# A change to a kernel

A Trainium2 kernel in raw Bass. Each change is traced through the code before it is run; then its result is given, and at the end why.

## The inputs

From the reference program:

~~~python
kernel_name = 'mk_dlrm_tower_d1_rec_r8_a82cc0'
~~~

The reference program's inputs, by name, type and shape:

~~~text
r_dense_features: float32 [2048, 128]
ids: int32 [2048, 26]
tbl_0: float32 [1000, 128]
tbl_1: float32 [1000, 128]
tbl_2: float32 [12500, 128]
tbl_3: float32 [1250, 128]
tbl_4: float32 [125000, 128]
tbl_5: float32 [1250, 128]
tbl_6: float32 [1250, 128]
tbl_7: float32 [1000, 128]
tbl_8: float32 [12500, 128]
tbl_9: float32 [1000, 128]
tbl_10: float32 [12500, 128]
tbl_11: float32 [1000, 128]
tbl_12: float32 [12500, 128]
tbl_13: float32 [1000, 128]
tbl_14: float32 [1000, 128]
tbl_15: float32 [12500, 128]
tbl_16: float32 [1000, 128]
tbl_17: float32 [12500, 128]
tbl_18: float32 [1000, 128]
tbl_19: float32 [1000, 128]
tbl_20: float32 [12500, 128]
tbl_21: float32 [1250, 128]
tbl_22: float32 [12500, 128]
tbl_23: float32 [1000, 128]
tbl_24: float32 [1000, 128]
tbl_25: float32 [1000, 128]
W_top1: float32 [607, 512]
b_top1: float32 [512]
W_top2: float32 [512, 256]
b_top2: float32 [256]
W_top3: float32 [256, 1]
~~~

## The kernel

This version passes the check below.

~~~python
from contextlib import ExitStack
import concourse.bass as bass
from concourse import mybir
F32 = mybir.dt.float32
F32R = mybir.dt.float32r
I32 = mybir.dt.int32
U32 = mybir.dt.uint32
ALU = mybir.AluOpType
ACT = mybir.ActivationFunctionType
P = 128
BATCH = 2048
D = 128
NF = 26
GROUP = 256
NGROUP = BATCH // GROUP
TILES = GROUP // P
NJ, NP = 4, 64
NQ = NP // TILES
SLOTS = NF + 1
ROWS = NJ * SLOTS - 1
VOCAB = [1000, 1000, 12500, 1250, 125000, 1250, 1250, 1000, 12500, 1000, 12500, 1000, 12500,
         1000, 1000, 12500, 1000, 12500, 1000, 1000, 12500, 1250, 12500, 1000, 1000, 1000]
NX = 7
SMALL = 1000
VC = 8
VP = SMALL // VC
PICKED = [f for f in range(NF) if VOCAB[f] == SMALL][:NX]
GATHERED = [f for f in range(NF) if f not in PICKED]
NG = len(GATHERED)
ORDER = GATHERED + PICKED
NPAIR = NF * (NF + 1) // 2
PCH = [(c, min(P, NPAIR - c)) for c in range(0, NPAIR, P)]
OFF = [s * NF - s * (s - 1) // 2 for s in range(NF)]
H1, H2 = 512, 256
M1, M2 = H1 // P, H2 // P
RING = 3
STAGE = 3
HALF = (NX + 1) // 2
TRUNS = [(s, min(4, NG + 1 - s)) for s in range(0, NG + 1, 4)]
TUNITS = [(t, s, n) for t in range(TILES) for s, n in TRUNS]
GUNITS = NP // 4
GTUNITS = [list(range(f, min(f + 4, NF))) for f in range(0, NF, 4)]
PICK_UNITS = [list(range(k, min(k + 2, NX))) for k in range(0, NX, 2)]
FILL = {"G": [0], "L1X": [], "GT": [1, 2], "ZT": [3, 4], "L1": [5], "L2": [6]}
NT = len(TRUNS)
T_FILL = {"L1": range(NT // 2), "L2": range(NT // 2, NT)}
PROLOGUE_T = [range(0), range(0), range(0, 2), range(2, 3), range(3, 4), range(4, NT), range(0)]
LATE = 5
MIDDLE = 2
E0, E1, G0, G1, T0, T1, H0, H1B = range(8)
BANK = {("PICK", u): (E0, E1)[u % 2] for u in range(len(PICK_UNITS))}
BANK |= {("T", u): (T0, T1, G0, G1)[u % 4] for u in range(NT)}
BANK |= {("G", u): (T0, T1, G0, G1)[u % 4] for u in range(GUNITS)}
BANK |= {("T", u): (E0, E1, H0, H1B)[(u - NT) % 4] for u in range(NT, 2 * NT)}
BANK |= {("GT", u): (T0, T1, G0, G1)[u % 4] for u in range(len(GTUNITS))}
BANK |= {("ZT", 0): G1, ("ZT", 1): T0, ("L1", 0): H0, ("L1", 1): H1B, ("L2", 0): H0, ("L2", 1): H1B, ("L3", 0): H0}
USES = list(BANK)
AHEAD = (GUNITS // TILES - 2, GUNITS // TILES - 2)
BEFORE = {use: sum(BANK[o] == BANK[use] for o in USES[:n]) for n, use in enumerate(USES)}
PER_GROUP = [sum(BANK[o] == b for o in USES) for b in range(8)]
FULL_BEFORE = {use: sum(BANK[o] == BANK[use] and o[0] != "PICK" for o in USES[:n]) for n, use in enumerate(USES)}
FULL_PER_GROUP = [sum(BANK[o] == b and o[0] != "PICK" for o in USES) for b in range(8)]
def gram_steps(units):
    steps = []
    for u in units:
        steps += [(v, j) for v, j in ((u, 3), (u - 1, 1), (u, 2), (u - 1, 0)) if v in units]
    return steps + [(units[-1], 1), (units[-1], 0)]
GRAM_STEPS = [gram_steps(range(n)) + gram_steps(range(n, GUNITS)) for n in AHEAD]
def build(nc, dense, idx, rows, gathered_tables, picked_tables, w1p, w1a, w1b, b1, w2, b2, w3,
          ident_in, vid_in, y):
    with ExitStack() as ctx:
        def sb(name, shape, dt=F32):
            return ctx.enter_context(nc.sbuf_tensor(name, shape, dt))
        def sem(name):
            return ctx.enter_context(nc.semaphore(name))
        idx_sb = [sb(f"idx{h}", [P, TILES, NG], U32) for h in (0, 1)]
        dense_sb = [sb(f"dense{h}", [P, TILES, D]) for h in (0, 1)]
        rows_sb = [sb(f"rows{q}", [P, HALF, GROUP], I32) for q in (0, 1)]
        E = sb("E", [P, 2 * TILES, NG, D])
        ET = sb("ET", [P, NP, NJ, SLOTS])
        shared = sb("shared", [P, max(STAGE * VC * D, NP * NF + BATCH)])
        raw = shared[:, 0:STAGE * VC * D].rearrange("p (n m) -> p n m", n=STAGE)
        G = shared[0:ROWS, 0:NP * NF].rearrange("q (p f) -> q p f", p=NP)
        Z = shared[0:NP, NP * NF:NP * NF + NJ * NPAIR].rearrange("p (j m) -> p j m", j=NJ)
        y_row = shared[NP:NP + 1, NP * NF:NP * NF + BATCH]
        table_hi = sb("table_hi", [P, NX, VC * D], F32R)
        table_lo = sb("table_lo", [P, NX, VC * D], F32R)
        onehot = sb("onehot", [P, RING, VC, GROUP], F32R)
        zT_hi = sb("zT_hi", [P, len(PCH), GROUP], F32R)
        zT_lo = sb("zT_lo", [P, len(PCH), GROUP], F32R)
        xT_hi = sb("xT_hi", [P, GROUP], F32R)
        xT_lo = sb("xT_lo", [P, GROUP], F32R)
        h1T = sb("h1T", [P, M1, GROUP])
        h2T = sb("h2T", [P, M2, GROUP])
        ident = sb("ident", [P, P])
        vid = sb("vid", [P, VC])
        w1p_hi = sb("w1p_hi", [P, len(PCH), H1], F32R)
        w1p_lo = sb("w1p_lo", [P, len(PCH), H1], F32R)
        w1d_hi = sb("w1d_hi", [P, H1], F32R)
        w1d_lo = sb("w1d_lo", [P, H1], F32R)
        w1_raw = E[:, 2 * TILES - 1, :, :].rearrange("p a b -> p (a b)")
        w1p_raw = w1_raw[:, 0:len(PCH) * H1].rearrange("p (c m) -> p c m", c=len(PCH))
        w1a_raw = w1_raw[:, 3 * H1:4 * H1]
        w1b_raw = h1T[:, 0:2, :].rearrange("p a b -> p (a b)")
        w2_sb = sb("w2_sb", [P, M1, H2])
        w3_sb = sb("w3_sb", [P, M2])
        b1_sb = sb("b1_sb", [P, M1])
        b2_sb = sb("b2_sb", [P, M2])
        bank = [ctx.enter_context(nc.psum_tensor(f"bank_{n}", [P, 512], F32))
                for n in ("E0", "E1", "G0", "G1", "T0", "T1", "H0", "H1")]
        consts_loaded = sem("consts_loaded")
        weights_loaded = sem("weights_loaded")
        w1_loaded = sem("w1_loaded")
        idx_loaded = [sem(f"idx_loaded{h}") for h in (0, 1)]
        dense_loaded = [sem(f"dense_loaded{h}") for h in (0, 1)]
        rows_loaded = [sem(f"rows_loaded{q}") for q in (0, 1)]
        raw_loaded = [sem(f"raw_loaded{n}") for n in range(STAGE)]
        gathered = [[sem(f"gathered{n}_{k}") for k in range(len(TRUNS))] for n in range(2 * TILES)]
        hi_ready = sem("hi_ready")
        lo_ready = sem("lo_ready")
        w1d_sum = sem("w1d_sum")
        w1_hi_ready = sem("w1_hi_ready")
        w1_ready = sem("w1_ready")
        z_hi_ready = sem("z_hi_ready")
        x_lo_ready = sem("x_lo_ready")
        onehot_ready = sem("onehot_ready")
        onehot_used = sem("onehot_used")
        bank_full = [sem(f"bank_full{b}") for b in range(8)]
        bank_empty = [sem(f"bank_empty{b}") for b in range(8)]
        pe_turns = sem("pe_turns")
        pool_turns = sem("pool_turns")
        block_copied = sem("block_copied")
        y_ready = sem("y_ready")
        y_stored = sem("y_stored")
        block = ctx.enter_context(nc.Block())
        def wait_empty(eng, use, i, h):
            b = BANK[use]
            eng.wait_ge(bank_empty[b], i * (2 * PER_GROUP[b]) + (h * PER_GROUP[b] + BEFORE[use] + 1))
        def wait_copied(eng, uses, i, h):
            for use in {BANK[u]: u for u in uses}.values():
                b = BANK[use]
                eng.wait_ge(bank_empty[b], i * (2 * PER_GROUP[b]) + (h * PER_GROUP[b] + BEFORE[use] + 2))
        def wait_full(eng, use, i, h):
            b = BANK[use]
            n = FULL_PER_GROUP[b]
            eng.wait_ge(bank_full[b], i * (2 * n) + (h * n + FULL_BEFORE[use] + 1))
        def picked(i, h, k):
            return i * (2 * NX) + (h * NX + k + 1)
        def blocks_until(h, step):
            return sum(j > 0 for _, j in GRAM_STEPS[h][:GRAM_STEPS[h].index(step) + 1])
        def group_no(i, h):
            return i * 2 + h
        def et_slots(tile, s, n):
            return ET[:, NQ * tile:NQ * (tile + 1), :, s:s + n].rearrange("d q j f -> d f j q")
        @block.sync
        def _(sync):
            def load_gather_inputs(i, h):
                g = group_no(i, h)
                sync.dma_start(idx_sb[h][:, :, :],
                               idx[bass.ds(g * TILES, TILES), :, :].rearrange("t p f -> p t f")
                               ).then_inc(idx_loaded[h], 16)
                sync.dma_start(dense_sb[h][:, :, :],
                               dense[bass.ds(g * TILES, TILES), :, :].rearrange("t p d -> p t d")
                               ).then_inc(dense_loaded[h], 16)
            def load_rows(i, h, first=False):
                for q in (0, 1):
                    tables = range(q * HALF, min((q + 1) * HALF, NX))
                    if not first:
                        sync.wait_ge(onehot_ready, picked(i, h - 1, tables[-1]))
                    src = rows[:, tables[0]:tables[-1] + 1, bass.ds(group_no(i, h) * GROUP, GROUP)]
                    sync.dma_start(rows_sb[q][:, 0:len(tables), :], src.to_broadcast([P, len(tables), GROUP])
                                   ).then_inc(rows_loaded[q], 16)
            def load_raw(n):
                if n >= STAGE:
                    sync.wait_ge(lo_ready, n - STAGE + 1)
                src = picked_tables[n].rearrange("(p c) d -> p (c d)", c=VC)
                for a, b in ((0, 112), (112, VP)):
                    sync.dma_start(raw[a:b, n % STAGE, :], src[a:b, :]).then_inc(raw_loaded[n % STAGE], 16)
            load_gather_inputs(0, 0)
            load_raw(0)
            load_rows(0, 0, first=True)
            load_raw(1)
            load_raw(2)
            load_gather_inputs(0, 1)
            for n in range(3, NX):
                load_raw(n)
            load_rows(0, 1)
            with sync.Fori(1, NGROUP // 2) as i:
                for h in (0, 1):
                    wait_full(sync, ("T", len(TUNITS) - 1), i - 1, h)
                    load_gather_inputs(i, h)
                    load_rows(i, h)
            sync.wait_ge(y_ready, 1)
            sync.dma_start(y.rearrange("(a s) -> a s", a=1), y_row).then_inc(y_stored, 16)
            sync.wait_ge(y_stored, 16)
        @block.gpsimd
        def _(pool):
            with pool.Fori(0, NGROUP // 2) as i:
                for h in (0, 1):
                    pool.wait_ge(idx_loaded[h], i * 16 + 16)
                    pool.sem_inc(pool_turns, 1)
                    for t in range(TILES):
                        if (h, t) == (1, TILES - 1):
                            pool.wait_ge(w1_ready, 1)
                        for run, (s, n) in enumerate(TRUNS):
                            for table in range(max(s, 1) - 1, s + n - 1):
                                pool.indirect_dma_start(
                                    out=E[:, h * TILES + t, table, :], out_offset=None,
                                    in_=gathered_tables[table],
                                    in_offset=bass.IndirectOffsetOnAxis(ap=idx_sb[h][:, t, table:table + 1], axis=0),
                                ).then_inc(gathered[h * TILES + t][run], 16)
        @block.tensor
        def _(pe):
            def pick(k, i, h, first=False):
                use = ("PICK", k // 2)
                pe.wait_ge(onehot_ready, picked(i, h, k))
                if k % 2 == 0 and not first:
                    wait_empty(pe, use, i, h)
                for c in range(VC):
                    for part in (table_hi, table_lo):
                        last = nc.tensor.matmul(
                            bank[BANK[use]][:, (k % 2) * GROUP:(k % 2 + 1) * GROUP],
                            part[0:VP, k, c * D:(c + 1) * D], onehot[0:VP, k % RING, c, :],
                            start=(c == 0 and part is table_hi), stop=(c == VC - 1 and part is table_lo))
                last.then_inc(onehot_used, 1)
            def fill(stage, i, h, more):
                if more:
                    for k in FILL[stage]:
                        pick(k, i, h + 1)
                    transpose_rows(T_FILL.get(stage, ()), i, h + 1)
            def transpose_rows(units, i, h):
                i, h = (i + 1, 0) if h == 2 else (i, h)
                for u in units:
                    t, s, n = TUNITS[u]
                    if s == 0:
                        pe.wait_ge(dense_loaded[h], i * 16 + 16)
                    tables = n - (s == 0)
                    pe.wait_ge(gathered[h * TILES + t][s // 4], i * (16 * tables) + 16 * tables)
                    wait_empty(pe, ("T", u), i, h)
                    b = BANK["T", u]
                    for k in range(n):
                        src = dense_sb[h][:, t, :] if s + k == 0 else E[:, h * TILES + t, s + k - 1, :]
                        last = nc.tensor.transpose(bank[b][:, k * P:(k + 1) * P], src, ident[:, :])
                    last.then_inc(bank_full[b], 1)
            def gram(units, i, h):
                for u in units:
                    t, first = divmod(u, GUNITS // TILES)
                    if u == 0:
                        wait_copied(pe, [("PICK", n) for n in range(len(PICK_UNITS))], i, h)
                    if first == 0:
                        wait_copied(pe, [("T", n) for n, unit in enumerate(TUNITS) if unit[0] == t], i, h)
                    b = BANK["G", u]
                    wait_empty(pe, ("G", u), i, h)
                    for k in range(4):
                        p = 4 * u + k
                        last = nc.tensor.matmul(
                            bank[b][0:ROWS, k * NJ * NF:(k + 1) * NJ * NF].rearrange("m (j f) -> m j f", j=NJ),
                            ET[:, p, :, :].rearrange("d j s -> d (j s)")[:, 1:], ET[:, p, :, 0:NF],
                            start=True, stop=True)
                    last.then_inc(bank_full[b], 1)
            def l1_out(m):
                return bank[BANK["L1", m // 2]][:, (m % 2) * GROUP:(m % 2 + 1) * GROUP]
            def group(i, h, more=True):
                gram(range(AHEAD[h]), i, h)
                transpose_rows(range(NT, 2 * NT), i, h)
                gram(range(AHEAD[h], GUNITS), i, h)
                fill("G", i, h, more)
                pe.wait_ge(weights_loaded, 16 * 4)
                pe.wait_ge(w1_ready, 1)
                pe.wait_ge(x_lo_ready, i * 2 + (h + 1))
                for u in (0, 1):
                    wait_empty(pe, ("L1", u), i, h)
                    for m in (2 * u, 2 * u + 1):
                        for n, (w, x) in enumerate(((w1d_hi, xT_hi), (w1d_hi, xT_lo), (w1d_lo, xT_hi))):
                            nc.tensor.matmul(l1_out(m), w[:, m * P:(m + 1) * P], x[:, :],
                                             start=(m % 2 == 0 and n == 0), stop=False)
                fill("L1X", i, h, more)
                wait_copied(pe, [("G", u) for u in range(GUNITS)], i, h)
                for u, slots in enumerate(GTUNITS):
                    b = BANK["GT", u]
                    wait_empty(pe, ("GT", u), i, h)
                    pe.sem_inc(pe_turns, 1)
                    for k, s in enumerate(slots):
                        last = nc.tensor.transpose(bank[b][0:NP, k * NJ * SLOTS:k * NJ * SLOTS + ROWS],
                                                   G[:, :, s], ident[0:ROWS, 0:ROWS])
                    last.then_inc(bank_full[b], 1)
                fill("GT", i, h, more)
                wait_copied(pe, [("GT", u) for u in range(len(GTUNITS))], i, h)
                pe.sem_inc(pe_turns, 1)
                for u, chunks in ((0, (0, 1)), (1, (2,))):
                    b = BANK["ZT", u]
                    for c in chunks:
                        c0, n = PCH[c]
                        for j in range(NJ):
                            col = (c - chunks[0]) * GROUP + j * NP
                            last = nc.tensor.transpose(bank[b][0:n, col:col + NP],
                                                       Z[:, j, c0:c0 + n], ident[0:NP, 0:NP])
                    last.then_inc(bank_full[b], 1)
                fill("ZT", i, h, more)
                pe.wait_ge(z_hi_ready, i * 4 + (2 * h + 1))
                for m in range(M1):
                    cols = slice(m * P, (m + 1) * P)
                    for c, (c0, n) in enumerate(PCH):
                        if (m, c) == (0, 2):
                            pe.wait_ge(z_hi_ready, i * 4 + (2 * h + 2))
                        for w in (w1p_hi, w1p_lo):
                            nc.tensor.matmul(l1_out(m), w[0:n, c, cols], zT_hi[0:n, c, :], start=False, stop=False)
                    if m == 0:
                        wait_copied(pe, [("ZT", 0), ("ZT", 1)], i, h)
                    for c, (c0, n) in enumerate(PCH):
                        last = nc.tensor.matmul(l1_out(m), w1p_hi[0:n, c, cols], zT_lo[0:n, c, :], start=False,
                                                stop=(m % 2 == 1 and c == len(PCH) - 1))
                    if m % 2:
                        last.then_inc(bank_full[BANK["L1", m // 2]], 1)
                fill("L1", i, h, more)
                for u in range(M2):
                    b = BANK["L2", u]
                    for c in range(M1):
                        if u == 0 and c % 2 == 0:
                            wait_copied(pe, [("L1", c // 2)], i, h)
                        last = nc.tensor.matmul(bank[b][:, 0:GROUP], w2_sb[:, c, u * P:(u + 1) * P], h1T[:, c, :],
                                                start=(c == 0), stop=(c == M1 - 1))
                    last.then_inc(bank_full[b], 1)
                fill("L2", i, h, more)
                b = BANK["L3", 0]
                for c in range(M2):
                    wait_copied(pe, [("L2", c)], i, h)
                    last = nc.tensor.matmul(bank[b][0:1, 0:GROUP], w3_sb[:, c:c + 1], h2T[:, c, :],
                                            start=(c == 0), stop=(c == M2 - 1))
                last.then_inc(bank_full[b], 1)
            for k in range(NX):
                pe.wait_ge(lo_ready, k + 1)
                pick(k, 0, 0, first=(k // 2 < 2))
                if k == 0:
                    pe.wait_ge(consts_loaded, 16 * 2)
                transpose_rows(PROLOGUE_T[k], 0, 0)
            with pe.Fori(0, NGROUP // 2 - 1) as i:
                group(i, 0)
                group(i, 1)
            group(NGROUP // 2 - 1, 0)
            group(NGROUP // 2 - 1, 1, more=False)
        @block.scalar
        def _(act):
            def copy_rows(units, i, h):
                i, h = (i + 1, 0) if h == 2 else (i, h)
                for u in units:
                    if TUNITS[u][1] // 4 % 2:
                        continue
                    t, s, n = TUNITS[u]
                    b = BANK["T", u]
                    wait_full(act, ("T", u), i, h)
                    if s == 0:
                        nc.scalar.activation(xT_hi[:, :].rearrange("d (j t q) -> d j t q", j=NJ, t=TILES)[:, :, t, :],
                                             bank[b][:, 0:P].rearrange("d (j q) -> d j q", j=NJ), ACT.Copy)
                    nc.scalar.activation(et_slots(t, s, n),
                                         bank[b][:, 0:n * P].rearrange("d (f j q) -> d f j q", f=n, j=NJ),
                                         ACT.Copy).then_inc(bank_empty[b], 1)
            def copy_picked(unit, i, h):
                ks = PICK_UNITS[unit]
                b = BANK["PICK", unit]
                act.wait_ge(onehot_used, picked(i, h, ks[-1]))
                s, n = NG + 1 + ks[0], len(ks)
                nc.scalar.activation(ET[:, :, :, s:s + n].rearrange("d p j f -> d f j p"),
                                     bank[b][:, 0:n * GROUP].rearrange("d (f j p) -> d f j p", f=n, j=NJ),
                                     ACT.Copy).then_inc(bank_empty[b], 1)
            def fill(stage, i, h, more):
                if more:
                    for unit, ks in enumerate(PICK_UNITS):
                        if ks[-1] in FILL[stage]:
                            copy_picked(unit, i, h + 1)
                    copy_rows(T_FILL.get(stage, ()), i, h + 1)
            def copy_gram(units, i, h):
                for u, j in gram_steps(units):
                    b = BANK["G", u]
                    rows = SLOTS * j + NF
                    src = bank[b][0:rows, 0:4 * NJ * NF].rearrange("m (k j f) -> m k j f", k=4, j=NJ)
                    if j == NJ - 1:
                        wait_full(act, ("G", u), i, h)
                    else:
                        act.wait_ge(block_copied, i * (2 * (NJ - 1) * GUNITS)
                                    + (h * (NJ - 1) * GUNITS + blocks_until(h, (u, j + 1))))
                    nc.scalar.activation(G[0:rows, 4 * u:4 * u + 4, :], src[:, :, j, :],
                                         ACT.Copy).then_inc(block_copied if j else bank_empty[b], 1)
            def group(i, h, more=True):
                copy_gram(range(AHEAD[h]), i, h)
                copy_rows(range(NT, 2 * NT), i, h)
                copy_gram(range(AHEAD[h], GUNITS), i, h)
                fill("G", i, h, more)
                fill("L1X", i, h, more)
                for u, slots in enumerate(GTUNITS):
                    b = BANK["GT", u]
                    wait_full(act, ("GT", u), i, h)
                    for k, s in enumerate(slots):
                        src = bank[b][0:NP, k * NJ * SLOTS:(k + 1) * NJ * SLOTS].rearrange("p (j f) -> p j f", j=NJ)
                        last = nc.scalar.activation(Z[:, :, OFF[s]:OFF[s] + NF - s], src[:, :, s:NF], ACT.Copy)
                    last.then_inc(bank_empty[b], 1)
                fill("GT", i, h, more)
                wait_full(act, ("ZT", 0), i, h)
                nc.scalar.activation(zT_hi[:, 0:2, :], bank[BANK["ZT", 0]][:, :].rearrange("m (c s) -> m c s", c=2),
                                     ACT.Copy).then_inc(z_hi_ready, 1)
                wait_full(act, ("ZT", 1), i, h)
                n = PCH[2][1]
                nc.scalar.activation(zT_hi[0:n, 2, :], bank[BANK["ZT", 1]][0:n, 0:GROUP], ACT.Copy
                                     ).then_inc(z_hi_ready, 1)
                fill("ZT", i, h, more)
                b = BANK["L1", 0]
                wait_full(act, ("L1", 0), i, h)
                for m in (0, 1):
                    last = nc.scalar.activation(h1T[:, m, :], bank[b][:, m * GROUP:(m + 1) * GROUP], ACT.Relu,
                                                bias=b1_sb[:, m:m + 1])
                last.then_inc(bank_empty[b], 1)
                fill("L1", i, h, more)
                b = BANK["L2", 0]
                wait_full(act, ("L2", 0), i, h)
                nc.scalar.activation(h2T[:, 0, :], bank[b][:, 0:GROUP], ACT.Relu,
                                     bias=b2_sb[:, 0:1]).then_inc(bank_empty[b], 1)
                fill("L2", i, h, more)
                b = BANK["L3", 0]
                wait_full(act, ("L3", 0), i, h)
                out = y_row[:, bass.ds(group_no(i, h) * GROUP, GROUP)]
                nc.scalar.activation(out.rearrange("a (t j q) -> a j t q", t=TILES, j=NJ),
                                     bank[b][0:1, 0:GROUP].rearrange("a (j t q) -> a j t q", j=NJ, t=TILES),
                                     ACT.Copy).then_inc(bank_empty[b], 1)
            act.dma_start(vid[:, :], vid_in).then_inc(consts_loaded, 16)
            act.dma_start(ident[:, :], ident_in).then_inc(consts_loaded, 16)
            for b in range(8):
                act.sem_inc(bank_empty[b], 1)
            act.dma_start(b1_sb[:, :], b1).then_inc(weights_loaded, 16)
            act.dma_start(b2_sb[:, :], b2).then_inc(weights_loaded, 16)
            act.dma_start(w3_sb[:, :], w3).then_inc(weights_loaded, 16)
            for n in range(NX):
                act.wait_ge(raw_loaded[n % STAGE], 32 * (n // STAGE + 1))
                nc.scalar.activation(table_hi[0:VP, n, :], raw[0:VP, n % STAGE, :], ACT.Copy).then_inc(hi_ready, 1)
                if n == 1:
                    act.dma_start(w1p_raw[:, 0:2, :], w1p[0:2 * P, :].rearrange("(c p) m -> p c m", p=P)
                                  ).then_inc(w1_loaded, 16)
                    act.dma_start(w1p_raw[0:PCH[2][1], 2, :], w1p[2 * P:NPAIR, :]).then_inc(w1_loaded, 16)
                    act.dma_start(w1a_raw, w1a).then_inc(w1_loaded, 16)
                    act.dma_start(w1b_raw, w1b).then_inc(w1_loaded, 16)
                    act.dma_start(w2_sb[:, :, :], w2.rearrange("(c p) m -> p c m", p=P)).then_inc(weights_loaded, 16)
                if n == NX - 2:
                    act.wait_ge(w1_loaded, 16 * 4)
                    nc.scalar.activation(w1p_hi[:, 0:2, :], w1p_raw[:, 0:2, :], ACT.Copy).then_inc(w1_hi_ready, 1)
                    nc.scalar.activation(w1p_hi[0:PCH[2][1], 2, :], w1p_raw[0:PCH[2][1], 2, :], ACT.Copy
                                         ).then_inc(w1_hi_ready, 1)
                for unit, ks in enumerate(PICK_UNITS):
                    if ks[-1] == n - 1:
                        copy_picked(unit, 0, 0)
                if n > 0:
                    copy_rows(PROLOGUE_T[n - 1], 0, 0)
            copy_picked(len(PICK_UNITS) - 1, 0, 0)
            copy_rows(PROLOGUE_T[NX - 1], 0, 0)
            act.wait_ge(w1d_sum, 1)
            nc.scalar.activation(w1d_hi[:, :], w1a_raw, ACT.Copy).then_inc(w1_hi_ready, 1)
            with act.Fori(0, NGROUP // 2 - 1) as i:
                group(i, 0)
                group(i, 1)
            group(NGROUP // 2 - 1, 0)
            group(NGROUP // 2 - 1, 1, more=False)
            wait_copied(act, [("L3", 0)], NGROUP // 2 - 1, 1)
            act.sem_inc(y_ready, 1)
        @block.vector
        def _(dve):
            def make_onehot(k, i, h, first=False):
                q = k // HALF
                if k % HALF == 0:
                    dve.wait_ge(rows_loaded[q], i * 32 + 16 * (h + 1))
                if k >= RING:
                    dve.wait_ge(onehot_used, picked(i, h, k - RING))
                elif not first:
                    dve.wait_ge(onehot_used, picked(i, h - 1, k + RING if k + RING < NX else k))
                for c in range(VC):
                    last = nc.vector.tensor_scalar(onehot[0:VP, k % RING, c, :], rows_sb[q][0:VP, k % HALF, :],
                                                   vid[0:VP, c:c + 1], None, op0=ALU.is_equal)
                last.then_inc(onehot_ready, 1)
            def copy_rows(units, i, h):
                i, h = (i + 1, 0) if h == 2 else (i, h)
                for u in units:
                    if TUNITS[u][1] // 4 % 2 == 0:
                        continue
                    t, s, n = TUNITS[u]
                    b = BANK["T", u]
                    wait_full(dve, ("T", u), i, h)
                    nc.vector.tensor_copy(et_slots(t, s, n),
                                          bank[b][:, 0:n * P].rearrange("d (f j q) -> d f j q", f=n, j=NJ)
                                          ).then_inc(bank_empty[b], 1)
            def group(i, h, more=True):
                if more:
                    for k in range(MIDDLE):
                        make_onehot(k, i, h + 1)
                copy_rows(range(NT, 2 * NT), i, h)
                wait_copied(dve, [("T", u) for u, (_, s, _) in enumerate(TUNITS) if s == 0], i, h)
                nc.vector.tensor_tensor(xT_lo[:, :].rearrange("d (j p) -> d j p", j=NJ),
                                        ET[:, :, :, 0].rearrange("d p j -> d j p"),
                                        xT_hi[:, :].bitcast(F32).rearrange("d (j p) -> d j p", j=NJ),
                                        op=ALU.subtract).then_inc(x_lo_ready, 1)
                if more:
                    for k in range(MIDDLE, LATE):
                        make_onehot(k, i, h + 1)
                for u, (c0, c1, n) in enumerate(((0, 2, P), (2, 3, PCH[2][1]))):
                    b = BANK["ZT", u]
                    dve.wait_ge(z_hi_ready, i * 4 + (2 * h + u + 1))
                    nc.vector.tensor_tensor(zT_lo[0:n, c0:c1, :],
                                            bank[b][0:n, 0:(c1 - c0) * GROUP].rearrange("m (c s) -> m c s", c=c1 - c0),
                                            zT_hi[0:n, c0:c1, :].bitcast(F32),
                                            op=ALU.subtract).then_inc(bank_empty[b], 1)
                if more:
                    for k in range(LATE, NX):
                        make_onehot(k, i, h + 1)
                b = BANK["L1", 1]
                wait_full(dve, ("L1", 1), i, h)
                for m in (2, 3):
                    last = nc.vector.tensor_scalar(h1T[:, m, :], bank[b][:, (m - 2) * GROUP:(m - 1) * GROUP],
                                                   b1_sb[:, m:m + 1], 0.0, op0=ALU.add, op1=ALU.max)
                last.then_inc(bank_empty[b], 1)
                if more:
                    copy_rows(T_FILL["L1"], i, h + 1)
                b = BANK["L2", 1]
                wait_full(dve, ("L2", 1), i, h)
                nc.vector.tensor_scalar(h2T[:, 1, :], bank[b][:, 0:GROUP], b2_sb[:, 1:2], 0.0,
                                        op0=ALU.add, op1=ALU.max).then_inc(bank_empty[b], 1)
                if more:
                    copy_rows(T_FILL["L2"], i, h + 1)
            dve.wait_ge(consts_loaded, 32)
            for n in range(NX):
                make_onehot(n, 0, 0, first=True)
                dve.wait_ge(hi_ready, n + 1)
                nc.vector.tensor_tensor(table_lo[0:VP, n, :], raw[0:VP, n % STAGE, :],
                                        table_hi[0:VP, n, :].bitcast(F32), op=ALU.subtract).then_inc(lo_ready, 1)
                if n > 0:
                    copy_rows(PROLOGUE_T[n - 1], 0, 0)
            copy_rows(PROLOGUE_T[NX - 1], 0, 0)
            dve.wait_ge(w1_loaded, 16 * 4)
            nc.vector.tensor_tensor(w1a_raw, w1a_raw, w1b_raw, op=ALU.add).then_inc(w1d_sum, 1)
            dve.wait_ge(w1_hi_ready, 2)
            nc.vector.tensor_tensor(w1p_lo[:, 0:2, :], w1p_raw[:, 0:2, :], w1p_hi[:, 0:2, :].bitcast(F32),
                                    op=ALU.subtract)
            m = PCH[2][1]
            nc.vector.tensor_tensor(w1p_lo[0:m, 2, :], w1p_raw[0:m, 2, :], w1p_hi[0:m, 2, :].bitcast(F32),
                                    op=ALU.subtract)
            dve.wait_ge(w1_hi_ready, 3)
            nc.vector.tensor_tensor(w1d_lo[:, :], w1a_raw, w1d_hi[:, :].bitcast(F32),
                                    op=ALU.subtract).then_inc(w1_ready, 1)
            with dve.Fori(0, NGROUP // 2 - 1) as i:
                group(i, 0)
                group(i, 1)
            group(NGROUP // 2 - 1, 0)
            group(NGROUP // 2 - 1, 1, more=False)
def _pair_row(a, b):
    f, g = min(a, b), max(a, b)
    return D + NF + f * (2 * NF - f - 1) // 2 + g - f - 1
def kernel(**inputs):
    import numpy as np
    import concourse.bacc as bacc
    from concourse.bass_utils import run_bass_kernel_spmd
    ids = np.ascontiguousarray(inputs["ids"])
    w1 = np.ascontiguousarray(inputs["W_top1"])
    order = [D + f for f in ORDER]
    for a in range(NF):
        order += [_pair_row(ORDER[a], ORDER[b]) for b in range(a + 1, NF)]
    vid = (VC * np.arange(P)[:, None] + np.arange(VC)[None, :]).astype(np.float32)
    host = {
        "dense": np.ascontiguousarray(inputs["r_dense_features"]).reshape(BATCH // P, P, D),
        "idx": np.ascontiguousarray(ids[:, GATHERED]).reshape(BATCH // P, P, NG),
        "rows": np.ascontiguousarray(ids[:, PICKED].T.reshape(NX, NGROUP, TILES, NJ, NQ).transpose(0, 1, 3, 2, 4)
                                     ).reshape(1, NX, BATCH),
        "w1p": np.ascontiguousarray(w1[order]),
        "w1a": np.ascontiguousarray(w1[:D]),
        "w1b": np.ascontiguousarray(w1[-D:]),
        "b1": np.ascontiguousarray(np.asarray(inputs["b_top1"]).reshape(M1, P).T),
        "w2": np.ascontiguousarray(inputs["W_top2"]),
        "b2": np.ascontiguousarray(np.asarray(inputs["b_top2"]).reshape(M2, P).T),
        "w3": np.ascontiguousarray(np.asarray(inputs["W_top3"]).reshape(M2, P).T),
        "ident": np.eye(P, dtype=np.float32),
        "vid": vid,
    }
    for f in range(NF):
        host[f"tbl_{f}"] = np.ascontiguousarray(inputs[f"tbl_{f}"])
    nc = bacc.Bacc("TRN2", target_bir_lowering=False, num_devices=1)
    ap = {k: nc.dram_tensor(f"in_{k}", a.shape, mybir.dt.from_np(a.dtype), kind="ExternalInput").ap()
          for k, a in host.items()}
    y = nc.dram_tensor("y", (BATCH,), F32, kind="ExternalOutput").ap()
    build(nc, ap["dense"], ap["idx"].bitcast(U32), ap["rows"],
          [ap[f"tbl_{f}"] for f in GATHERED], [ap[f"tbl_{f}"] for f in PICKED],
          ap["w1p"], ap["w1a"], ap["w1b"], ap["b1"], ap["w2"], ap["b2"], ap["w3"], ap["ident"], ap["vid"], y)
    r = run_bass_kernel_spmd(nc, [{f"in_{k}": a for k, a in host.items()}], core_ids=[0])
    return r.results[0]["y"].reshape(BATCH, 1)
~~~

## The check

Each version is built for the chip and then run in the instruction-level simulator with its race detector on. The run must end, and the outputs must be finite and agree with the reference within bounds. A version can fail by a data race, a semaphore race, a deadlock, NaN or inf, wrong values, a read of memory that it has not written, or a refusal by the build. The simulator fills memory that was never written with NaN and refuses most reads of bytes that still belong to an earlier tile.

## Change 1, to the kernel above

~~~diff
--- before.py
+++ after.py
@@ -28,9 +28,16 @@
 GATHERED = [f for f in range(NF) if f not in PICKED]
 NG = len(GATHERED)
 ORDER = GATHERED + PICKED
-NPAIR = NF * (NF + 1) // 2
-PCH = [(c, min(P, NPAIR - c)) for c in range(0, NPAIR, P)]
-OFF = [s * NF - s * (s - 1) // 2 for s in range(NF)]
+MAIN = [range(0, 12, 2), range(1, 12, 2)]
+REST = [range(12, NF, 2), range(13, NF, 2)]
+def runs(slots):
+    return sum(NF - s for s in slots)
+NMAIN, NREST = [runs(m) for m in MAIN], [runs(r) for r in REST]
+CHUNK = [NMAIN[0], NMAIN[1], NP + NREST[1]]
+ZCOLS = NMAIN[0] + CHUNK[2]
+REST_ROWS = [(0, NP), (NP, CHUNK[2])]
+OFF = [runs(MAIN[s % 2][:s // 2]) if s in MAIN[s % 2] else
+       NMAIN[0] + NP * (s % 2) + runs(range(REST[s % 2][0], s, 2)) for s in range(NF)]
 H1, H2 = 512, 256
 M1, M2 = H1 // P, H2 // P
 RING = 3
@@ -39,7 +46,7 @@
 TRUNS = [(s, min(4, NG + 1 - s)) for s in range(0, NG + 1, 4)]
 TUNITS = [(t, s, n) for t in range(TILES) for s, n in TRUNS]
 GUNITS = NP // 4
-GTUNITS = [list(range(f, min(f + 4, NF))) for f in range(0, NF, 4)]
+GTUNITS = [list(range(s, min(s + 8, NF), 2)) for s in range(0, NF, 8)]
 PICK_UNITS = [list(range(k, min(k + 2, NX))) for k in range(0, NX, 2)]
 FILL = {"G": [0], "L1X": [], "GT": [1, 2], "ZT": [3, 4], "L1": [5], "L2": [6]}
 NT = len(TRUNS)
@@ -53,7 +60,7 @@
 BANK |= {("G", u): (T0, T1, G0, G1)[u % 4] for u in range(GUNITS)}
 BANK |= {("T", u): (E0, E1, H0, H1B)[(u - NT) % 4] for u in range(NT, 2 * NT)}
 BANK |= {("GT", u): (T0, T1, G0, G1)[u % 4] for u in range(len(GTUNITS))}
-BANK |= {("ZT", 0): G1, ("ZT", 1): T0, ("L1", 0): H0, ("L1", 1): H1B, ("L2", 0): H0, ("L2", 1): H1B, ("L3", 0): H0}
+BANK |= {("ZT", 0): T0, ("ZT", 1): T1, ("L1", 0): H0, ("L1", 1): H1B, ("L2", 0): H0, ("L2", 1): H1B, ("L3", 0): H0}
 USES = list(BANK)
 AHEAD = (GUNITS // TILES - 2, GUNITS // TILES - 2)
 BEFORE = {use: sum(BANK[o] == BANK[use] for o in USES[:n]) for n, use in enumerate(USES)}
@@ -78,28 +85,28 @@
         rows_sb = [sb(f"rows{q}", [P, HALF, GROUP], I32) for q in (0, 1)]
         E = sb("E", [P, 2 * TILES, NG, D])
         ET = sb("ET", [P, NP, NJ, SLOTS])
-        shared = sb("shared", [P, max(STAGE * VC * D, NP * NF + BATCH)])
+        shared = sb("shared", [P, max(STAGE * VC * D, NF * NP + NJ * ZCOLS)])
         raw = shared[:, 0:STAGE * VC * D].rearrange("p (n m) -> p n m", n=STAGE)
-        G = shared[0:ROWS, 0:NP * NF].rearrange("q (p f) -> q p f", p=NP)
-        Z = shared[0:NP, NP * NF:NP * NF + NJ * NPAIR].rearrange("p (j m) -> p j m", j=NJ)
-        y_row = shared[NP:NP + 1, NP * NF:NP * NF + BATCH]
+        G = shared[0:ROWS, 0:NF * NP].rearrange("q (f p) -> q f p", p=NP)
+        Z = shared[:, NF * NP:NF * NP + NJ * ZCOLS].rearrange("p (j m) -> p j m", j=NJ)
+        y_row = sb("y_row", [1, 2, GROUP])
         table_hi = sb("table_hi", [P, NX, VC * D], F32R)
         table_lo = sb("table_lo", [P, NX, VC * D], F32R)
         onehot = sb("onehot", [P, RING, VC, GROUP], F32R)
-        zT_hi = sb("zT_hi", [P, len(PCH), GROUP], F32R)
-        zT_lo = sb("zT_lo", [P, len(PCH), GROUP], F32R)
+        zT_hi = sb("zT_hi", [P, len(CHUNK), GROUP], F32R)
+        zT_lo = sb("zT_lo", [P, len(CHUNK), GROUP], F32R)
         xT_hi = sb("xT_hi", [P, GROUP], F32R)
         xT_lo = sb("xT_lo", [P, GROUP], F32R)
         h1T = sb("h1T", [P, M1, GROUP])
         h2T = sb("h2T", [P, M2, GROUP])
         ident = sb("ident", [P, P])
         vid = sb("vid", [P, VC])
-        w1p_hi = sb("w1p_hi", [P, len(PCH), H1], F32R)
-        w1p_lo = sb("w1p_lo", [P, len(PCH), H1], F32R)
+        w1p_hi = sb("w1p_hi", [P, len(CHUNK), H1], F32R)
+        w1p_lo = sb("w1p_lo", [P, len(CHUNK), H1], F32R)
         w1d_hi = sb("w1d_hi", [P, H1], F32R)
         w1d_lo = sb("w1d_lo", [P, H1], F32R)
         w1_raw = E[:, 2 * TILES - 1, :, :].rearrange("p a b -> p (a b)")
-        w1p_raw = w1_raw[:, 0:len(PCH) * H1].rearrange("p (c m) -> p c m", c=len(PCH))
+        w1p_raw = w1_raw[:, 0:len(CHUNK) * H1].rearrange("p (c m) -> p c m", c=len(CHUNK))
         w1a_raw = w1_raw[:, 3 * H1:4 * H1]
         w1b_raw = h1T[:, 0:2, :].rearrange("p a b -> p (a b)")
         w2_sb = sb("w2_sb", [P, M1, H2])
@@ -130,8 +137,7 @@
         pe_turns = sem("pe_turns")
         pool_turns = sem("pool_turns")
         block_copied = sem("block_copied")
-        y_ready = sem("y_ready")
-        y_stored = sem("y_stored")
+        y_stored = [sem(f"y_stored{h}") for h in (0, 1)]
         block = ctx.enter_context(nc.Block())
         def wait_empty(eng, use, i, h):
             b = BANK[use]
@@ -148,6 +154,11 @@
             return i * (2 * NX) + (h * NX + k + 1)
         def blocks_until(h, step):
             return sum(j > 0 for _, j in GRAM_STEPS[h][:GRAM_STEPS[h].index(step) + 1])
+        def zt_main():
+            return bank[BANK["ZT", 0]][0:NMAIN[0], :].rearrange("m (j a p) -> m a j p", j=NJ, a=2)
+        def zt_rest(a):
+            r0, r1 = REST_ROWS[a]
+            return bank[BANK["ZT", 1]][r0:r1, :].rearrange("m (j a p) -> m a j p", j=NJ, a=2)[:, a, :, :]
         def group_no(i, h):
             return i * 2 + h
         def et_slots(tile, s, n):
@@ -190,9 +201,8 @@
                     wait_full(sync, ("T", len(TUNITS) - 1), i - 1, h)
                     load_gather_inputs(i, h)
                     load_rows(i, h)
-            sync.wait_ge(y_ready, 1)
-            sync.dma_start(y.rearrange("(a s) -> a s", a=1), y_row).then_inc(y_stored, 16)
-            sync.wait_ge(y_stored, 16)
+            for h in (0, 1):
+                sync.wait_ge(y_stored[h], NGROUP // 2 * 16 + 1)
         @block.gpsimd
         def _(pool):
             with pool.Fori(0, NGROUP // 2) as i:
@@ -281,35 +291,32 @@
                     wait_empty(pe, ("GT", u), i, h)
                     pe.sem_inc(pe_turns, 1)
                     for k, s in enumerate(slots):
-                        last = nc.tensor.transpose(bank[b][0:NP, k * NJ * SLOTS:k * NJ * SLOTS + ROWS],
-                                                   G[:, :, s], ident[0:ROWS, 0:ROWS])
+                        last = nc.tensor.transpose(bank[b][:, k * NJ * SLOTS:k * NJ * SLOTS + ROWS],
+                                                   G[:, s:s + 2, :].rearrange("q f p -> q (f p)"),
+                                                   ident[0:ROWS, 0:ROWS])
                     last.then_inc(bank_full[b], 1)
                 fill("GT", i, h, more)
                 wait_copied(pe, [("GT", u) for u in range(len(GTUNITS))], i, h)
                 pe.sem_inc(pe_turns, 1)
-                for u, chunks in ((0, (0, 1)), (1, (2,))):
+                for u, (c0, n) in enumerate(((0, NMAIN[0]), (NMAIN[0], CHUNK[2]))):
                     b = BANK["ZT", u]
-                    for c in chunks:
-                        c0, n = PCH[c]
-                        for j in range(NJ):
-                            col = (c - chunks[0]) * GROUP + j * NP
-                            last = nc.tensor.transpose(bank[b][0:n, col:col + NP],
-                                                       Z[:, j, c0:c0 + n], ident[0:NP, 0:NP])
+                    for j in range(NJ):
+                        last = nc.tensor.transpose(bank[b][0:n, j * P:(j + 1) * P], Z[:, j, c0:c0 + n], ident[:, :])
                     last.then_inc(bank_full[b], 1)
                 fill("ZT", i, h, more)
                 pe.wait_ge(z_hi_ready, i * 4 + (2 * h + 1))
                 for m in range(M1):
                     cols = slice(m * P, (m + 1) * P)
-                    for c, (c0, n) in enumerate(PCH):
+                    for c, n in enumerate(CHUNK):
                         if (m, c) == (0, 2):
                             pe.wait_ge(z_hi_ready, i * 4 + (2 * h + 2))
                         for w in (w1p_hi, w1p_lo):
                             nc.tensor.matmul(l1_out(m), w[0:n, c, cols], zT_hi[0:n, c, :], start=False, stop=False)
                     if m == 0:
                         wait_copied(pe, [("ZT", 0), ("ZT", 1)], i, h)
-                    for c, (c0, n) in enumerate(PCH):
+                    for c, n in enumerate(CHUNK):
                         last = nc.tensor.matmul(l1_out(m), w1p_hi[0:n, c, cols], zT_lo[0:n, c, :], start=False,
-                                                stop=(m % 2 == 1 and c == len(PCH) - 1))
+                                                stop=(m % 2 == 1 and c == len(CHUNK) - 1))
                     if m % 2:
                         last.then_inc(bank_full[BANK["L1", m // 2]], 1)
                 fill("L1", i, h, more)
@@ -379,7 +386,7 @@
                     else:
                         act.wait_ge(block_copied, i * (2 * (NJ - 1) * GUNITS)
                                     + (h * (NJ - 1) * GUNITS + blocks_until(h, (u, j + 1))))
-                    nc.scalar.activation(G[0:rows, 4 * u:4 * u + 4, :], src[:, :, j, :],
+                    nc.scalar.activation(G[0:rows, :, 4 * u:4 * u + 4].rearrange("m f k -> m k f"), src[:, :, j, :],
                                          ACT.Copy).then_inc(block_copied if j else bank_empty[b], 1)
             def group(i, h, more=True):
                 copy_gram(range(AHEAD[h]), i, h)
@@ -391,17 +398,23 @@
                     b = BANK["GT", u]
                     wait_full(act, ("GT", u), i, h)
                     for k, s in enumerate(slots):
-                        src = bank[b][0:NP, k * NJ * SLOTS:(k + 1) * NJ * SLOTS].rearrange("p (j f) -> p j f", j=NJ)
-                        last = nc.scalar.activation(Z[:, :, OFF[s]:OFF[s] + NF - s], src[:, :, s:NF], ACT.Copy)
+                        for a in (0, 1):
+                            src = bank[b][NP * a:NP * (a + 1), k * NJ * SLOTS:(k + 1) * NJ * SLOTS].rearrange(
+                                "p (j f) -> p j f", j=NJ)
+                            last = nc.scalar.activation(
+                                Z[NP * a:NP * (a + 1), :, OFF[s + a]:OFF[s + a] + NF - s - a],
+                                src[:, :, s + a:NF], ACT.Copy)
                     last.then_inc(bank_empty[b], 1)
                 fill("GT", i, h, more)
                 wait_full(act, ("ZT", 0), i, h)
-                nc.scalar.activation(zT_hi[:, 0:2, :], bank[BANK["ZT", 0]][:, :].rearrange("m (c s) -> m c s", c=2),
-                                     ACT.Copy).then_inc(z_hi_ready, 1)
+                n = NMAIN[0]
+                nc.scalar.activation(zT_hi[0:n, 0:2, :].rearrange("m a (j p) -> m a j p", j=NJ),
+                                     zt_main(), ACT.Copy).then_inc(z_hi_ready, 1)
                 wait_full(act, ("ZT", 1), i, h)
-                n = PCH[2][1]
-                nc.scalar.activation(zT_hi[0:n, 2, :], bank[BANK["ZT", 1]][0:n, 0:GROUP], ACT.Copy
-                                     ).then_inc(z_hi_ready, 1)
+                for a, (r0, r1) in enumerate(REST_ROWS):
+                    last = nc.scalar.activation(zT_hi[r0:r1, 2, :].rearrange("m (j p) -> m j p", j=NJ),
+                                                zt_rest(a), ACT.Copy)
+                last.then_inc(z_hi_ready, 1)
                 fill("ZT", i, h, more)
                 b = BANK["L1", 0]
                 wait_full(act, ("L1", 0), i, h)
@@ -417,14 +430,19 @@
                 fill("L2", i, h, more)
                 b = BANK["L3", 0]
                 wait_full(act, ("L3", 0), i, h)
-                out = y_row[:, bass.ds(group_no(i, h) * GROUP, GROUP)]
-                nc.scalar.activation(out.rearrange("a (t j q) -> a j t q", t=TILES, j=NJ),
+                act.wait_ge(y_stored[h], i * 16 + 1)
+                nc.scalar.activation(y_row[:, h, :].rearrange("a (t j q) -> a j t q", t=TILES, j=NJ),
                                      bank[b][0:1, 0:GROUP].rearrange("a (j t q) -> a j t q", j=NJ, t=TILES),
                                      ACT.Copy).then_inc(bank_empty[b], 1)
+                wait_copied(act, [("L3", 0)], i, h)
+                act.dma_start(y[bass.ds(group_no(i, h) * GROUP, GROUP)].rearrange("(a s) -> a s", a=1),
+                              y_row[:, h, :]).then_inc(y_stored[h], 16)
             act.dma_start(vid[:, :], vid_in).then_inc(consts_loaded, 16)
             act.dma_start(ident[:, :], ident_in).then_inc(consts_loaded, 16)
             for b in range(8):
                 act.sem_inc(bank_empty[b], 1)
+            for h in (0, 1):
+                act.sem_inc(y_stored[h], 1)
             act.dma_start(b1_sb[:, :], b1).then_inc(weights_loaded, 16)
             act.dma_start(b2_sb[:, :], b2).then_inc(weights_loaded, 16)
             act.dma_start(w3_sb[:, :], w3).then_inc(weights_loaded, 16)
@@ -432,17 +450,13 @@
                 act.wait_ge(raw_loaded[n % STAGE], 32 * (n // STAGE + 1))
                 nc.scalar.activation(table_hi[0:VP, n, :], raw[0:VP, n % STAGE, :], ACT.Copy).then_inc(hi_ready, 1)
                 if n == 1:
-                    act.dma_start(w1p_raw[:, 0:2, :], w1p[0:2 * P, :].rearrange("(c p) m -> p c m", p=P)
-                                  ).then_inc(w1_loaded, 16)
-                    act.dma_start(w1p_raw[0:PCH[2][1], 2, :], w1p[2 * P:NPAIR, :]).then_inc(w1_loaded, 16)
+                    act.dma_start(w1p_raw[:, :, :], w1p.rearrange("(c p) m -> p c m", p=P)).then_inc(w1_loaded, 16)
                     act.dma_start(w1a_raw, w1a).then_inc(w1_loaded, 16)
                     act.dma_start(w1b_raw, w1b).then_inc(w1_loaded, 16)
                     act.dma_start(w2_sb[:, :, :], w2.rearrange("(c p) m -> p c m", p=P)).then_inc(weights_loaded, 16)
                 if n == NX - 2:
-                    act.wait_ge(w1_loaded, 16 * 4)
-                    nc.scalar.activation(w1p_hi[:, 0:2, :], w1p_raw[:, 0:2, :], ACT.Copy).then_inc(w1_hi_ready, 1)
-                    nc.scalar.activation(w1p_hi[0:PCH[2][1], 2, :], w1p_raw[0:PCH[2][1], 2, :], ACT.Copy
-                                         ).then_inc(w1_hi_ready, 1)
+                    act.wait_ge(w1_loaded, 16 * 3)
+                    nc.scalar.activation(w1p_hi[:, :, :], w1p_raw[:, :, :], ACT.Copy).then_inc(w1_hi_ready, 1)
                 for unit, ks in enumerate(PICK_UNITS):
                     if ks[-1] == n - 1:
                         copy_picked(unit, 0, 0)
@@ -457,8 +471,6 @@
                 group(i, 1)
             group(NGROUP // 2 - 1, 0)
             group(NGROUP // 2 - 1, 1, more=False)
-            wait_copied(act, [("L3", 0)], NGROUP // 2 - 1, 1)
-            act.sem_inc(y_ready, 1)
         @block.vector
         def _(dve):
             def make_onehot(k, i, h, first=False):
@@ -497,13 +509,17 @@
                 if more:
                     for k in range(MIDDLE, LATE):
                         make_onehot(k, i, h + 1)
-                for u, (c0, c1, n) in enumerate(((0, 2, P), (2, 3, PCH[2][1]))):
-                    b = BANK["ZT", u]
-                    dve.wait_ge(z_hi_ready, i * 4 + (2 * h + u + 1))
-                    nc.vector.tensor_tensor(zT_lo[0:n, c0:c1, :],
-                                            bank[b][0:n, 0:(c1 - c0) * GROUP].rearrange("m (c s) -> m c s", c=c1 - c0),
-                                            zT_hi[0:n, c0:c1, :].bitcast(F32),
-                                            op=ALU.subtract).then_inc(bank_empty[b], 1)
+                dve.wait_ge(z_hi_ready, i * 4 + (2 * h + 1))
+                n = NMAIN[0]
+                nc.vector.tensor_tensor(zT_lo[0:n, 0:2, :].rearrange("m a (j p) -> m a j p", j=NJ), zt_main(),
+                                        zT_hi[0:n, 0:2, :].bitcast(F32).rearrange("m a (j p) -> m a j p", j=NJ),
+                                        op=ALU.subtract).then_inc(bank_empty[BANK["ZT", 0]], 1)
+                dve.wait_ge(z_hi_ready, i * 4 + (2 * h + 2))
+                for a, (r0, r1) in enumerate(REST_ROWS):
+                    last = nc.vector.tensor_tensor(zT_lo[r0:r1, 2, :].rearrange("m (j p) -> m j p", j=NJ), zt_rest(a),
+                                                   zT_hi[r0:r1, 2, :].bitcast(F32).rearrange("m (j p) -> m j p", j=NJ),
+                                                   op=ALU.subtract)
+                last.then_inc(bank_empty[BANK["ZT", 1]], 1)
                 if more:
                     for k in range(LATE, NX):
                         make_onehot(k, i, h + 1)
@@ -530,15 +546,12 @@
                 if n > 0:
                     copy_rows(PROLOGUE_T[n - 1], 0, 0)
             copy_rows(PROLOGUE_T[NX - 1], 0, 0)
-            dve.wait_ge(w1_loaded, 16 * 4)
+            dve.wait_ge(w1_loaded, 16 * 3)
             nc.vector.tensor_tensor(w1a_raw, w1a_raw, w1b_raw, op=ALU.add).then_inc(w1d_sum, 1)
+            nc.vector.memset(Z[:, :, :], 0.0)
+            dve.wait_ge(w1_hi_ready, 1)
+            nc.vector.tensor_tensor(w1p_lo[:, :, :], w1p_raw[:, :, :], w1p_hi[:, :, :].bitcast(F32), op=ALU.subtract)
             dve.wait_ge(w1_hi_ready, 2)
-            nc.vector.tensor_tensor(w1p_lo[:, 0:2, :], w1p_raw[:, 0:2, :], w1p_hi[:, 0:2, :].bitcast(F32),
-                                    op=ALU.subtract)
-            m = PCH[2][1]
-            nc.vector.tensor_tensor(w1p_lo[0:m, 2, :], w1p_raw[0:m, 2, :], w1p_hi[0:m, 2, :].bitcast(F32),
-                                    op=ALU.subtract)
-            dve.wait_ge(w1_hi_ready, 3)
             nc.vector.tensor_tensor(w1d_lo[:, :], w1a_raw, w1d_hi[:, :].bitcast(F32),
                                     op=ALU.subtract).then_inc(w1_ready, 1)
             with dve.Fori(0, NGROUP // 2 - 1) as i:
@@ -555,16 +568,21 @@
     from concourse.bass_utils import run_bass_kernel_spmd
     ids = np.ascontiguousarray(inputs["ids"])
     w1 = np.ascontiguousarray(inputs["W_top1"])
-    order = [D + f for f in ORDER]
+    w1p = np.zeros((len(CHUNK) * P, H1), w1.dtype)
     for a in range(NF):
-        order += [_pair_row(ORDER[a], ORDER[b]) for b in range(a + 1, NF)]
+        pairs = [D + ORDER[b] if a == 0 else _pair_row(ORDER[a - 1], ORDER[b]) for b in range(a, NF)]
+        if a in MAIN[a % 2]:
+            first = P * (a % 2) + OFF[a]
+        else:
+            first = 2 * P + OFF[a] - NMAIN[0]
+        w1p[first:first + len(pairs)] = w1[pairs]
     vid = (VC * np.arange(P)[:, None] + np.arange(VC)[None, :]).astype(np.float32)
     host = {
         "dense": np.ascontiguousarray(inputs["r_dense_features"]).reshape(BATCH // P, P, D),
         "idx": np.ascontiguousarray(ids[:, GATHERED]).reshape(BATCH // P, P, NG),
         "rows": np.ascontiguousarray(ids[:, PICKED].T.reshape(NX, NGROUP, TILES, NJ, NQ).transpose(0, 1, 3, 2, 4)
                                      ).reshape(1, NX, BATCH),
-        "w1p": np.ascontiguousarray(w1[order]),
+        "w1p": w1p,
         "w1a": np.ascontiguousarray(w1[:D]),
         "w1b": np.ascontiguousarray(w1[-D:]),
         "b1": np.ascontiguousarray(np.asarray(inputs["b_top1"]).reshape(M1, P).T),
~~~

### Trace

1. The hunks in order.
- Constants: MAIN, REST, NMAIN, NREST, CHUNK, ZCOLS, REST_ROWS and a new OFF replace NPAIR and PCH.
- GTUNITS holds even slots only; ZT moves to banks T0 and T1.
- `shared` is resized, G becomes [row, f, p], Z takes 128 partitions, `y_row` gets its own tensor, and zT and w1p go by CHUNK.
- Semaphores: `y_ready` goes and `y_stored` becomes two. The helpers `zt_main` and `zt_rest` are new.
- Sync: it now only waits on `y_stored`.
- PE: GT transposes take two slots, ZT takes 128 partitions, and L1 goes by CHUNK.
- Act: G, Z and zT_hi copies, per-group y DMA, the w1p load and its hi part.
- DVE: zT_lo, memset of Z, w1p_lo and the new wait counts.
- Host: padded w1p.

2. Constants. NMAIN = 26+24+22+20+18+16 = 126 and 25+23+21+19+17+15 = 120. NREST = 56 and 49. CHUNK = [126, 120, 113], ZCOLS = 239. The sum 126+120+56+49 = 351 equals the old NPAIR. OFF[2] = 26, OFF[3] = 25, OFF[12] = 126, OFF[13] = 190, and OFF[25] = 190+48 = 238, the last column of Z.

3. Banks. NT = 5. T0 holds T0, T4, four G, GT0 and ZT0: 8 uses. T1 holds T1, four G, GT1 and ZT1: 7. G0 and G1 hold one T, four G and one GT: 6 each. Each use has exactly one `bank_empty` increment, ZT's two coming from DVE. GT0 waits for h*8+7, which is the initial 1 plus six copies. `wait_copied` on ZT0 wants 9, and on ZT1 8; both are reached. Next group's T0 transpose wants 9 too. Counts agree for h = 0 and 1 and for i = 3.

4. Is ZT0 allowed to overwrite T0 without `wait_empty`? PE first does `wait_copied(pe, [("GT", u) ...])`, covering all four banks. Closed. While DVE reads T0, Act reads T1. DVE reads T1 only after the second `z_hi_ready`, whose increment sits on the later of Act's two reads. PE's ZT fill picks use E0 and E1. No two engines meet in a bank.

5. Space. `shared` goes from 3712 to max(3072, 1664+956 = 2620) = 3072 words, 2560 bytes less. `y_row` adds 2048 bytes. The total shrinks.

6. G layout. Act writes `G[0:rows, :, 4*u:4*u+4]` viewed as m k f, shape [rows, 4, 26], equal to the source. The j = 3 copy covers all 107 rows and each lower j waits on `block_copied` for the one above, over the same elements. Units now interleave in memory but touch disjoint p. PE's `G[:, s:s+2, :]` merges to 128 contiguous columns. The output is [128, 107] at k*108, at most 431 columns. The unit with slot 24 covers 24 and 25, so no index leaves the 26.

7. Z writes. The source takes bank partitions 64a to 64a+63 and columns 27j+f with f from s+a to 25, so the unwritten column 107 is not read. Even slots land in partitions 0-63, odd ones in 64-127, at OFF. The ZT transpose gives columns j*128 + a*64 + p, which `"m (j a p) -> m a j p"` matches. `zt_rest(0)` takes rows 0-63 and `zt_rest(1)` rows 64-112; start partitions 0 and 64 are matched on both sides.

8. Holes: who writes Z columns 120-125 of the upper half, columns 182-189 and the other gaps? `nc.vector.memset(Z[:, :, :], 0.0)` does. Later groups write the same places, so the gaps stay zero. Bank rows 56-63 of the rest chunk are therefore zero and meet zero weights. Chunk 1's matmuls read only 120 rows.

9. Memset ordering. Z lies over raw slots 1 and 2. Act's raw reads are finished, by `dve.wait_ge(hi_ready, n + 1)` at n = 6, and that also implies the loads landed. DVE's own `table_lo` reads for n = 4 and 5 have no semaphore before the memset. This is a write after an earlier read on one queue. The Trainium skill calls VectorE strict FIFO and says the next op does not start until the pipe empties; its stated hazard is read-after-write. Further DVE instructions also stand between. The write cannot pass the reads.
Act's first Z write follows a GT transpose, and PE issues those after `pe.wait_ge(w1_ready, 1)`, incremented by a DVE instruction after the memset. PE's read of the zeros has the same wait. Closed.

10. Reuse across groups. Act overwrites G after all GT `wait_full`, so PE has read it. Act overwrites Z after both ZT `wait_full`. zT_hi and zT_lo are rewritten only after Act has seen the L1 results and DVE has taken its own L1 half; DVE's ZT reads finished before PE passed `wait_copied` on ZT.

11. Operand shapes. `tensor_tensor` now has three free dims: bank steps 64, 128, 1. The Trainium skill's page on DVE scalar operands gives this layout three 3-D patterns, with partitions outside the pattern by the encoding described for SBUF, so it fits. Only one input is in PSUM. The activations use three free dims as well, within the 4-D layout.

12. Weights. `w1_loaded` now gets three DMAs, 48, matching both waits. `w1_hi_ready` gets 1 then 2, matching DVE's waits. All 384 rows of w1p are loaded, so the full-tile hi and lo parts read no unwritten byte. The pool waits for `w1_ready` before gathering over that part of E.

13. Host rows. Slot a pairs with b+1 for b from a. For a = 0 that is `D + ORDER[b]`, otherwise `_pair_row(ORDER[a - 1], ORDER[b])`. `first` is 128*(a%2)+OFF[a], or 256+OFF[a]-126, e.g. a = 13 gives 320 = 256+64, matching zT row 64 of chunk 2.

14. Output. `y_stored[h]` starts at 1 by `act.sem_inc`. At i = 0 Act waits for 1, at i = 1 for 17, at i = 3 for 49; sync waits for 65 = 1+4*16. One DMA at a time is in flight per semaphore, so no partial count can meet a wait. Act waits on its own L3 `bank_empty` count before issuing the DMA (H0: four uses, value h*4+5), so the DMA reads finished data. The rewrite of `y_row[:, h, :]` waits for the previous store.

15. The skill's DMA page says a DMA semaphore "must be 0 at first DMA use", and here it is 1. Does that change a value? The increments remain 1 and multiples of 16 and every wait accounts for the 1. Whether a build check enforces the rule cannot be read from the lines; by the arithmetic it works.

16. Weighing: no race, gap or count fault follows. The riskiest new access is PE's full 128-partition read of Z with its unfilled columns, closed by the memset and `pe.wait_ge(w1_ready, 1)`. The seeded DMA semaphore is the residual doubt. The forecast is a pass.

Verdict before the run: it passes the check (chance of passing: 82 in 100).

### Result

The version failed with a data race.

~~~text
RaceCondition: Single-core race (core 0)
WRITE(shared) without proper synchronization with prior op READ(shared) which is DVE instruction #55, but this WRITE is only synchronized with DVE instructions through #46.
Prior Instruction I-3379 : DVE TensorTensor wait:S[hi_ready]>=6 out=[dt.float32r@table_lo_set+5120:[[7168, 125], [1, 1024]]] in=[dt.float32@shared_set+2048:[[3072, 125], [1, 1024]], dt.float32@table_hi_set+5120:[[7168, 125], [1, 1024]]] op=AluOpType.subtract  update:S[lo_ready]++1
Current Instruction I-3395 : DVE Memset out=[dt.float32@shared_set+1664:[[3072, 128], [1, 956]]] mode=Const constant=0 
~~~

## Trying a fix

The message pairs two DVE instructions. The prior one reads `shared_set+2048`, 1024 words, and writes `table_lo_set+5120`: the `table_lo` subtraction for n = 5, reading raw slot 5 % 3 = 2. The current one is change 1's `nc.vector.memset(Z[:, :, :], 0.0)`, writing words 1664 to 2619 of `shared`, so words 2048 to 2619 meet. DVE has synchronized only through #46, and the read is #55. Step 9 saw this pair but let queue order settle it; the check wants a completion wait. The `hi_ready` wait covers Act's reads only. A repair must supply a DVE wait on the subtractions' own `lo_ready` before the memset. NX counts all seven, n = 4 and 5 included; the memset must stay ahead of `w1_ready`.

~~~diff
--- before.py
+++ after.py
@@ -549,4 +549,5 @@
             dve.wait_ge(w1_loaded, 16 * 3)
             nc.vector.tensor_tensor(w1a_raw, w1a_raw, w1b_raw, op=ALU.add).then_inc(w1d_sum, 1)
+            dve.wait_ge(lo_ready, NX)
             nc.vector.memset(Z[:, :, :], 0.0)
             dve.wait_ge(w1_hi_ready, 1)
~~~

Each subtraction increments `lo_ready` once, so the wait for 7 is met by earlier DVE instructions alone and cannot deadlock. It orders both overlapping raw reads, n = 4 and n = 5, before the memset. No count or space total changes. PE and Act still meet the zeros only behind `w1_ready`. What remains is a fault the early stop hid, chiefly in the seeded `y_stored` or the new layouts; their arithmetic holds, so a pass is likely. Chance of passing: 86 in 100.

The patched version passed the check.

The run confirms that the wait removes the race and that no other fault shows under the check; the patched version was not run on a chip. It cures the fault, keeps every line of the change and gives up only DVE's freedom to begin the memset before its subtractions complete. For the forecast's "both overlapping raw reads": DVE's reads for n = 1, 2, 4 and 5 all overlap Z, and all but n = 5 were already ordered. The try's "The `hi_ready` wait covers Act's reads only" is too narrow: its count of 7 also carries `lo_ready` 4, through sync's reload for n = 6, and so DVE's reads up to n = 3. Its "must supply a DVE wait on the subtractions' own `lo_ready`" is too strict: any DVE wait before the memset that carries the count of 6, directly or through another engine, orders the n = 5 read, and n = 6 reads raw slot 0, which Z does not touch.

## Why change 1 failed

Queue order on DVE does not satisfy the race check for a write after a read, as the message shows; a completion wait or an explicit drain must. Before the change no DVE instruction wrote Z; Act did, behind PE's `lo_ready` waits.

On a chip harm is not to be expected: the Trainium skill gives VectorE a strict FIFO and reports same-engine staleness for read-after-write. Eleven DVE operations intervene here (not run).

The trace in hindsight. Step 9 went wrong. It found the exact pair, the reads of `table_lo` for n = 4 and 5 against the memset, then closed it with "The write cannot pass the reads", arguing from strict FIFO and pipe drain. That answers whether bytes are damaged; it does not supply the ordering the race detector demands.

The printed code shows that the other reuses of raw are fenced: `sync.wait_ge(lo_ready, n - STAGE + 1)` before a reload, and PE's `pe.wait_ge(lo_ready, k + 1)` waits ahead of Act's first writes of G and Z. The memset had no such wait for n = 5.

Step 9 also erred in listing n = 4 as unordered. PE transposes T unit 3 after its wait for `lo_ready` 5, and DVE's `wait_full` on that unit carries the count, which is why the message says #46. No later DVE wait before the memset carries 6. Step 16 then said "no race" follows, and placed the doubt on the seeded `y_stored`. The patched version keeps that seed and passes, so it is no fault under this check.

To carry over. When a raw Bass change adds a write over bytes that the same engine read earlier, under the same name or an alias, find the wait or explicit drain that tells that engine, directly or through another engine, that its own last overlapping read has completed. Queue order may protect the data on the chip and still be a race for this checker.
